# A change to a kernel

A Trainium2 kernel in raw Bass for eight cores. Each change is traced through the code before it is run; then its result is given, and at the end why.

## The inputs

From the reference program:

~~~python
kernel_name = 'mk_sandwich_d1_jaxref_2048_db4f90'
def setup_inputs(seed: int = 0):
    np.random.seed(seed)
    _w = jnp.asarray
    def _L0_attn_setup():
        import jax, jax.numpy as jnp
        import numpy as np
        N_HEADS = 32
        N_KV_HEADS = 8
        ROPE_THETA = 10000.0
        def _rope(x):
            B, S, H, D = x.shape
            inv_freq = 1.0 / ROPE_THETA ** (jnp.arange(0, D, 2, dtype=jnp.float32) / D)
            ang = jnp.arange(S, dtype=jnp.float32)[:, None] * inv_freq[None, :]
            cos = jnp.cos(ang)[None, :, None, :].astype(x.dtype)
            sin = jnp.sin(ang)[None, :, None, :].astype(x.dtype)
            x1 = x[..., 0::2]
            x2 = x[..., 1::2]
            r1 = x1 * cos - x2 * sin
            r2 = x1 * sin + x2 * cos
            return jnp.stack([r1, r2], axis=-1).reshape(B, S, H, D)
        key = jax.random.key(seed)
        ks = jax.random.split(key, 5)
        dim, kv_dim = (2048, 512)
        B, S = (2, 1024)
        s = 0.02
        return {'x': jax.random.normal(ks[0], (B, S, dim), dtype=jnp.float32), 'wq': jax.random.normal(ks[1], (dim, dim), dtype=jnp.float32) * s, 'wk': jax.random.normal(ks[2], (dim, kv_dim), dtype=jnp.float32) * s, 'wv': jax.random.normal(ks[3], (dim, kv_dim), dtype=jnp.float32) * s, 'wo': jax.random.normal(ks[4], (dim, dim), dtype=jnp.float32) * s}
    _L0_attn_in = _L0_attn_setup()
    def _L0_ffn_setup():
        import jax, jax.numpy as jnp
        import numpy as np
        @jax.custom_vjp
        def ste_sign(x):
            return jnp.sign(x)
        def _ste_fwd(x):
            return (jnp.sign(x), None)
        def _ste_bwd(_, g):
            return (g,)
        ste_sign.defvjp(_ste_fwd, _ste_bwd)
        D_MODEL = 2048
        D_HIDDEN = 8192
        key = jax.random.key(seed)
        k_x, k_up, k_dn = jax.random.split(key, 3)
        x = jax.random.normal(k_x, (2, 2048, D_MODEL), dtype=jnp.float32)
        up_weight = jax.random.normal(k_up, (D_HIDDEN, D_MODEL), dtype=jnp.float32) * 0.02
        down_weight = jax.random.normal(k_dn, (D_MODEL, D_HIDDEN), dtype=jnp.float32) * 0.02
        up_scale = jnp.ones((D_HIDDEN,), dtype=jnp.float32)
        down_scale = jnp.ones((D_MODEL,), dtype=jnp.float32)
        output_scale = jnp.ones((1,), dtype=jnp.float32)
        return {'x': x, 'up_weight': up_weight, 'down_weight': down_weight, 'up_scale': up_scale, 'down_scale': down_scale, 'output_scale': output_scale}
    _L0_ffn_in = _L0_ffn_setup()
    _d = {
        "L0_attn_x": _L0_attn_in["x"],
        "L0_attn_wq": _L0_attn_in["wq"],
        "L0_attn_wk": _L0_attn_in["wk"],
        "L0_attn_wv": _L0_attn_in["wv"],
        "L0_attn_wo": _L0_attn_in["wo"],
        "L0_ffn_up_weight": _L0_ffn_in["up_weight"],
        "L0_ffn_down_weight": _L0_ffn_in["down_weight"],
        "L0_ffn_up_scale": _L0_ffn_in["up_scale"],
        "L0_ffn_down_scale": _L0_ffn_in["down_scale"],
        "L0_ffn_output_scale": _L0_ffn_in["output_scale"],
    }
    _x0 = _d["L0_attn_x"]
    _d["L0_attn_x"] = jax.random.normal(jax.random.fold_in(jax.random.key(seed), 1), (2, 4096, 2048), dtype=_x0.dtype)
    del _x0
    return _d
~~~

## The kernel

This version passes the check below. Parts that the changes do not touch are left out, as marked.

~~~python
import numpy as np
from contextlib import ExitStack
import concourse.bass as bass
import concourse.mybir as mybir
from concourse.bass_utils import run_bass_kernel_spmd
F32 = mybir.dt.float32
BF16 = mybir.dt.bfloat16
AF = mybir.ActivationFunctionType
ALU = mybir.AluOpType
ENGINES = ("sync", "gpsimd", "tensor", "vector", "scalar")
KB = 1024
NT = 32
class Prog:
# ... lines 14 to 21 left out
    def sem(self, name):
        self.sems[name] = self.stack.enter_context(self.nc.semaphore(name))
        self.cnt[name] = 0
    def do(self, eng, fn, sig=None, inc=1):
# ... lines 26 to 31 left out
    def wait(self, eng, *toks):
        for tok in toks:
            if tok is None:
                continue
            sig, val = tok
            if val <= 0 or self.seen[eng].get(sig, 0) >= val:
                continue
            self.seen[eng][sig] = val
            self.buf[eng].append(("wait", sig, val))
    def now(self, sig):
        return (sig, self.cnt[sig])
    def v(self, fn):
        return self.do("vector", fn, "v")
    def s(self, fn):
        return self.do("scalar", fn, "s")
    def mm(self, out, lhsT, rhs, start, stop, sig=False):
        return self.do("tensor", lambda e: e.matmul(out, lhsT, rhs, start=start, stop=stop),
                       "t" if sig else None)
    def tr(self, out, in_, ident, sig=False):
        return self.do("tensor", lambda e: e.transpose(out, in_, ident), "t" if sig else None)
    def dma(self, eng, out, in_, sig):
        return self.do(eng, lambda e: e.dma_start(out=out, in_=in_), sig, 16)
    def flush(self):
        for eng in ENGINES:
# ... lines 56 to 68 left out
            {"sync": self.block.sync, "gpsimd": self.block.gpsimd, "tensor": self.block.tensor,
             "vector": self.block.vector, "scalar": self.block.scalar}[eng](body)
def build_nc():
# ... lines 72 to 79 stand in the diff
    ups = nc.dram_tensor("ups", [128, 64], F32, kind="ExternalInput")
    dns = nc.dram_tensor("dns", [1, 2048], F32, kind="ExternalInput")
    outsc = nc.dram_tensor("outsc", [1, 1], F32, kind="ExternalInput")
    csn = nc.dram_tensor("csn", [4096, 96], F32, kind="ExternalInput")
# ... lines 84 to 89 stand in the diff
    stack = ExitStack()
    with stack, nc.Block() as block:
        p = Prog(nc, block, stack)
# ... lines 93 to 99 stand in the diff
        epsb = at("epsb", 0.5, 1, F32)
        ebias = at("ebias", 0.5625, 1, F32)
        outs_sb = at("outs_sb", 0.625, 1, F32)
# ... lines 103 to 143 stand in the diff
        hid = [at("hida", Z + 48, 16 * 512, BF16), at("hidb", Z + 80, 16 * 512, BF16)]
        dacc = at("dacc", Z + 112, 8 * 2048, F32)
        sf_sb = at("sf_sb", Z + 176, 2048, F32)
        xr_lo = [at(f"xr_lo{i}", Z + kb, 2048, F32) for i, kb in enumerate((32, 40, 96, 104))]
        bst8 = at("bst8", 1.0625, 8 * 24, F32)
# ... lines 149 to 163 stand in the diff
            if t >= NT:
# ... lines 165 to 189 stand in the diff
        def ln_scalars(b, t_st):
            p.wait("vector", *t_st)
# ... lines 192 to 204 left out
        def front(t):
            if t >= NT:
                return
            b = t % 2
            p.wait("vector", t_x[t], bst_free[b])
            t_st = [p.v(lambda e, k=k: e.bn_stats(bst[b][:, k * 6:k * 6 + 6],
                                                  xb[b][:, k * 512:(k + 1) * 512])) for k in range(4)]
            ln_scalars(b, t_st)
            p.wait("scalar", t_x[t], xn_free[b])
            t_xn[t] = p.s(lambda e: e.activation(xn[b][:], xb[b][:], AF.Identity,
                                                 bias=mv[b][:, 4:5], scale=mv[b][:, 3:4]))
            bst_free[b] = t_xn[t]
# ... lines 217 to 223 stand in the diff
            b = t % 2
            own = t < 8
            toks = []
            for h in range(2):
                p.wait("tensor", t_xn[t], tp_free[h], t_id)
                t_tp = None
                for j in range(8):
                    ic = h * 8 + j
                    t_tp = p.tr(tpP[h][:, j * 128:(j + 1) * 128], xn[b][:, ic * 128:(ic + 1) * 128],
                                id_bf[:], sig=(j == 7))
                xn_free[b] = t_tp
# ... lines 235 to 393 stand in the diff
        ps2 = stack.enter_context(ExitStack())
        sc = [ps2.enter_context(nc.psum_tensor(f"sc{i}", [128, 1024], F32)) for i in range(3)]
# ... lines 396 to 402 stand in the diff
        t_pv = [None] * NS
        pv_free = [None]
        qt_used = {}
        now = [0]
        vec = [0.0]
        def s_mm(s):
            if s >= NS:
                return
            hf, pi, qs, k2 = steps[s]
            pp, j = pi // 4, pi % 4
            if k2 == 0 and qs == 0 and j == 0:
                for t in range(4 * hf, 4 * hf + 4):
# ... lines 415 to 421 stand in the diff
                    t_s[s] = p.mm(sc[s % 3][:, r * 512 + c * 256:r * 512 + c * 256 + 256],
                                  KT[64 * r:64 * r + 64, k0:k0 + 128],
                                  q_[64 * r:64 * r + 64, j * 512 + qs * 256:j * 512 + qs * 256 + 256],
                                  True, True, sig=(c == 1 and r == 1))
            qt_used[hf, pp] = t_s[s]
        def s_exp(s):
            if s >= NS:
                return
            p.wait("scalar", t_s[s], t_eb, t_pv[s - NE] if s >= NE else None)
            t_e[s] = p.s(lambda e: e.activation(ex[s % NE][:], sc[s % 3][:], AF.Exp,
                                                bias=ebias[:], scale=0.125))
        def s_pv(s):
            hf, pi, qs, k2 = steps[s]
            pp = pi // 4
            p.wait("tensor", t_e[s], t_ones, t_ones2)
            if k2 == 0:
# ... lines 438 to 444 stand in the diff
                        pv[:, r * 256:(r + 1) * 256], VT[:, o:o + 128],
# ... lines 446 to 449 left out
        t_ao = {}
        def s_norm(s):
            hf, pi, qs, k2 = steps[s]
# ... lines 453 to 470 stand in the diff
        def until(at_):
            while now[0] < at_ + 0.7:
                yield
        f_free = [None]
        t_wl = {}
        def load_blk(buf, dst, src, row, waits):
            t_wl[buf] = []
            for k in range(4):
                p.wait("gpsimd", *(waits[k] if waits else ()))
# ... lines 480 to 485 stand in the diff
            for ic in range(16):
# ... lines 487 to 519 stand in the diff
        xF_free = [None]
        yF_free = [None, None]
        bF_free = [None, None]
        xn2F_free = [None]
        t_x2T = [None] * 8
        t_n = [None] * 4
        def o_acc(t, q, grab):
# ... lines 527 to 529 left out
            p.wait("tensor", f_free[0])
            tk = None
            for ic in range(16):
                p.wait("tensor", t_wl["wf"][ic // 4], t_ao[0, ic])
                tk = p.mm(fP[:], aoT[0][:, ic * 512 + t * 128: ic * 512 + t * 128 + 128],
# ... lines 535 to 541 stand in the diff
            p.v(lambda e: e.tensor_copy(yF[b][:, q * 512:(q + 1) * 512], fP[:]))
            f_free[0] = p.v(lambda e: e.bn_stats(bst[b][:, q * 6:q * 6 + 6], fP[:]))
            yield from until(vec_busy(1.45))
        def o_scalars(b):
            p.wait("vector", p.now("v"))
# ... lines 547 to 554 left out
        def o_norm(t):
# ... lines 556 to 562 stand in the diff
            t_y = p.v(lambda e: e.tensor_scalar(y[:], y[:], mv[b][:, 3:4], mv[b][:, 4:5], ALU.mult, ALU.add))
            vec_busy(1.4)
# ... lines 565 to 580 left out
            vec_busy(2.8)
# ... lines 582 to 588 stand in the diff
            yield from until(vec_busy(1.5))
            t_n[t] = t_
        def o_turn(t):
            if t_n[t] is None or t_x2T[t] is not None:
                return
            for h in range(2):
                p.wait("tensor", t_n[t], f_free[0])
                t_tp = None
# ... lines 597 to 604 stand in the diff
                    bass.AP(xn2T[0], h * 8 * 512 + t * 128, [[16 * 512, 128], [512, 8], [1, 128]]),
# ... lines 606 to 623 stand in the diff
            load_panels(2, "wp2", [wo_free[0][3][0]])
            for t in (2, 3):
                while t_x2T[t] is None:
# ... lines 627 to 636 stand in the diff
            p.wait("gpsimd", *waits)
            for k in range(4):
                t_wp[q] = p.dma("gpsimd", wo_q[q][:, k * 2048:(k + 1) * 2048],
                                wo[q * 128:(q + 1) * 128, k * 2048:(k + 1) * 2048], sig)
# ... lines 641 to 643 left out
        fill = fills()
        for s in range(3):
            s_mm(s)
        s_exp(0)
# ... lines 648 to 653 stand in the diff
            s_exp(g + 3)
# ... lines 655 to 657 left out
                s_norm(g + 1)
# ... lines 659 to 665 stand in the diff
        ps3 = stack.enter_context(ExitStack())
# ... lines 667 to 669 left out
        t_xn2 = [None] * 8
# ... lines 671 to 679 left out
        def stage_w(n, k, sl, eng="sync"):
            src, row = (upw, (n // 8) * 4 + n % 8) if n % 8 < 4 else (dnw, (n // 8) * 4 + n % 8 - 4)
            p.wait(eng, stg_free[sl])
# ... lines 683 to 698 left out
        def wo_mm(t):
# ... lines 700 to 703 left out
            def one(q, ic):
                p.wait("tensor", *(t_wl["wf"] if q == 0 else [t_wp[q]]))
                p.wait("tensor", t_ao[1, ic])
# ... lines 707 to 721 left out
        def wo_ln(t):
# ... lines 723 to 747 left out
            p.wait("sync", t_xn2[t])
        def wo_turn(t):
            b = t % 2
            wT = woP[b].ap().bitcast(BF16)
            p.wait("tensor", t_xn2[t])
            for h in range(2):
# ... lines 754 to 760 left out
                p.wait("vector", t_tp)
# ... lines 762 to 766 left out
        p.wait("scalar", *att)
# ... lines 768 to 775 stand in the diff
        sign_w(0, 0, 0)
# ... lines 777 to 792 left out
        o_done = t_w[7][3]
# ... lines 794 to 797 left out
        t_da = {}
# ... lines 799 to 805 stand in the diff
        def up(n, hcl, s_):
            U = (n // 8) % 2
            hc = (n % 8) * 4 + hcl
            a = hc % 2
            tk = None
            p.wait("tensor", acc_free[U, a * 2 + s_])
            for ic in range(16):
                p.wait("tensor", t_sign[n, ic // 4])
                tk = p.mm(half[U][:, a * 1024 + s_ * 512: a * 1024 + (s_ + 1) * 512],
# ... lines 815 to 818 left out
            p.wait("vector", tk, t_ups, hid_free[s_])
# ... lines 820 to 824 left out
        def down(n, gr, i, j, bank=None):
# ... lines 826 to 828 left out
            if j == 0:
                p.wait("tensor", acc_free[hb, ib])
# ... lines 831 to 833 left out
        def fold(n, gr, i, t_g, bank=None):
# ... lines 835 to 884 left out
        p.wait("tensor", *t_x2T[0:4])
# ... lines 886 to 888 left out
        p.wait("sync", t_x2T[7])
# ... lines 890 to 894 left out
        p.wait("tensor", *t_x2T[4:8])
# ... lines 896 to 899 left out
        for qt in range(4):
            U = qt % 2
# ... lines 902 to 953 left out
        p.wait("sync", p.now("so"))
# ... lines 955 to 958 left out
    for pp in range(4):
# ... lines 960 to 966 left out
    csn = np.zeros((4096, 96), np.float32)
# ... lines 968 to 971 left out
def make_in_maps(L0_attn_x, L0_attn_wq, L0_attn_wk, L0_attn_wv, L0_attn_wo,
# ... lines 973 to 975 left out
    def rows(w):
        return np.ascontiguousarray(np.asarray(w).reshape(16, 128, 512).transpose(1, 0, 2)).reshape(128, 8192)
    wq_h = np.asarray(L0_attn_wq).reshape(2048, 32, 64)[:, heads].reshape(16, 128, 4, 512)
# ... lines 979 to 985 stand in the diff
        np.asarray(L0_ffn_down_weight).reshape(4, 512, 4, 16, 128).transpose(2, 0, 4, 3, 1)).reshape(2048, 8192)
    ups = np.ascontiguousarray(np.asarray(L0_ffn_up_scale).reshape(64, 128).T)
    in_maps = []
    for c in range(8):
# ... lines 990 to 996 stand in the diff
            "csn": _tables(qc),
# ... lines 998 to 1009 left out
~~~

## The check

Each version is built for the chip and then run in the instruction-level simulator with its race detector on. The run must end, and the outputs must be finite and agree with the reference within bounds. A version can fail by a data race, a semaphore race, a deadlock, NaN or inf, wrong values, a read of memory that it has not written, or a refusal by the build. The simulator fills memory that was never written with NaN and refuses most reads of bytes that still belong to an earlier tile.

## Change 1, to the kernel above

~~~diff
--- before.py
+++ after.py
@@ -72,8 +72,7 @@
     nc = bass.Bass("TRN2", target_bir_lowering=False)
     x = nc.dram_tensor("x", [4096, 2048], F32, kind="ExternalInput")
     wq = nc.dram_tensor("wq", [4 * 128, 8192], F32, kind="ExternalInput")
-    wk = nc.dram_tensor("wk", [128, 8192], F32, kind="ExternalInput")
-    wv = nc.dram_tensor("wv", [128, 8192], F32, kind="ExternalInput")
+    wkv = nc.dram_tensor("wkv", [2 * 128, 8192], F32, kind="ExternalInput")
     wo = nc.dram_tensor("wo", [4 * 128, 8192], F32, kind="ExternalInput")
     upw = nc.dram_tensor("upw", [2048, 8192], F32, kind="ExternalInput")
     dnw = nc.dram_tensor("dnw", [2048, 8192], F32, kind="ExternalInput")
@@ -84,6 +83,7 @@
     ident = nc.dram_tensor("ident", [128, 128], F32, kind="ExternalInput")
     out = nc.dram_tensor("out", [1024, 2048], F32, kind="ExternalOutput")
     xr2sp = nc.dram_tensor("xr2sp", [1024, 2048], F32, kind="Internal")
+    xsp = nc.dram_tensor("xsp", [24 * 128, 2048], BF16, kind="Internal")
     base = ((nc.sbuf_base + 63) // 64) * 64
     def at(name, kb, cols, dt, parts=128):
         return nc.alloc_sbuf_tensor_at(name, [parts, cols], dt, offset=base + int(kb * KB))
@@ -93,7 +93,7 @@
         for s in ("t", "v", "s", "x0", "x1", "cs0", "cs1", "cs2", "cs3", "cso", "c0", "c1", "g", "idl", "wql",
                   "wa0", "wa1", "wa2", "wa3", "wb0", "wb1", "wb2", "wb3", "wf0", "wf1", "wf2", "wf3",
                   "wp1", "wp2", "wp3", "sg0", "sg1", "sg2", "sg3",
-                  "xr0", "xr1", "xr2", "xr3", "sp0", "sp1", "sp2", "so"):
+                  "xr0", "xr1", "xr2", "xr3", "sp0", "sp1", "sp2", "so", "xs0", "xs1", "xs2", "rl0", "rl1"):
             p.sem(s)
         id_bf = at("id_bf", 0, 128, BF16)
         ups_sb = at("ups_sb", 0.25, 64, F32)
@@ -103,41 +103,43 @@
         bst = [at(f"bst{i}", 0.6875 + 0.125 * i, 24, F32) for i in range(2)]
         mv = [at(f"mv{i}", 0.9375 + 0.0625 * i, 8, F32) for i in range(2)]
         cs_own = at("cs_own", 1.0625, 8 * 96, F32)
-        kqF = at("kqF", 4.0625, 512, BF16)
-        Z = 5.125
+        Z = 4.125
         KT = at("KT", Z, 4 * 4096, BF16)
-        VT = at("VT", Z + 32, 32 * 768, BF16)
+        VT = at("VT", Z + 32, 4 * 32 * 192, BF16)
         xnT_own = at("xnT_own", Z + 80, 16 * 1024, BF16)
         aoT = [at(f"aoT{i}", Z + 128 + 16 * i, 16 * 512, BF16) for i in range(2)]
-        QTa = [at(f"QTa{i}", Z + 160 + 4 * i, 4 * 512, BF16) for i in range(2)]
-        QTb = [at(f"QTb{i}", Z + 168 + 4 * i, 4 * 512, BF16) for i in range(4)]
-        wstg = [at(f"wstg{i}", Z + 48 + 8 * i, 2048, F32) for i in range(4)]
-        wq0_sb = at("wq0_sb", Z + 64, 16 * 512, BF16)
-        wk_sb = at("wk_sb", Z + 112, 16 * 512, BF16)
-        wv_sb = at("wv_sb", Z + 128, 16 * 512, BF16)
-        xb = [at(f"xb{i}", Z + 144 + 8 * i, 2048, F32) for i in range(2)]
-        xn = [at(f"xn{i}", Z + 172 + 4 * i, 2048, BF16) for i in range(2)]
-        xnT_rg = [at(f"xnT_rg{i}", Z + 180 + 4 * i, 2048, BF16) for i in range(2)]
-        rpS = [at(f"rpS{i}", Z + 188 + 2 * i, 512, F32) for i in range(2)]
-        kqS = [at(f"kqS{i}", Z + 192 + i, 512, BF16) for i in range(4)]
-        cs_rg = [at(f"cs_rg{i}", Z + 196 + 0.375 * i, 96, F32) for i in range(4)]
+        QT = [[at(f"QT{h}{i}", Z + 160 + 8 * h + 4 * i, 4 * 512, BF16) for i in range(2)] for h in range(2)]
+        wstg = [at(f"wstg{i}", Z + kb, 2048, F32) for i, kb in enumerate((56, 64, 72, 184))]
+        wkv0 = at("wkv0", Z + 112, 16 * 512, BF16)
+        wq0 = [at(f"wq0_{i}", Z + 128 + 16 * i, 16 * 512, BF16) for i in range(2)]
+        xb = [at(f"xb{i}", Z + 16 + 8 * i, 2048, F32) for i in range(2)]
+        xn = [at(f"xn{i}", Z + 176 + 4 * i, 2048, BF16) for i in range(2)]
+        xnT_rg = [at(f"xnT_rg{i}", Z + 56 + 4 * i, 2048, BF16) for i in range(3)]
+        rpS = [at(f"rpS{i}", Z + 192 + 2 * i, 512, F32) for i in range(2)]
+        kS = [at(f"kS{i}", Z + 196 + 0.5 * i, 256, BF16) for i in range(2)]
+        qS = [at(f"qS{i}", Z + 197 + i, 512, BF16) for i in range(2)]
+        cs_rg = [at(f"cs_rg{i}", Z + 199 + 0.375 * i, 96, F32) for i in range(4)]
         wqA = at("wqA", Z + 112, 16 * 512, BF16)
-        wqB = at("wqB", Z + 144, 16 * 512, BF16)
+        W2 = at("W2", Z + 176, 16 * 512, BF16)
+        xnT_rl = [at(f"xnT_rl{i}", Z + 136 + 4 * i, 2048, BF16) for i in range(2)]
+        rpF = [at(f"rpF{i}", Z + 152 + 2 * i, 512, F32) for i in range(2)]
+        kqF = at("kqF", Z + 156, 512, BF16)
+        kF = at("kF", Z + 157, 256, BF16)
+        cs_f = [at(f"cs_f{i}", Z + 158 + 0.375 * i, 96, F32) for i in range(2)]
         NE = 4
-        ex = [at(f"ex{i}", Z + 184 + 2 * i, 1024, BF16) for i in range(NE)]
-        nsA = at("nsA", Z + 192, 512, F32)
-        den = at("den", Z + 196, 256, F32)
-        rpF = [at(f"rpF{i}", Z + 198 + 2 * i, 512, F32) for i in range(2)]
+        ex = [at(f"ex{i}", Z + 192 + 2 * i, 1024, BF16) for i in range(NE)]
+        nsA = at("nsA", Z + 200, 512, F32)
+        den = at("den", Z + 202, 256, F32)
         wo0 = at("wo0", Z + 80, 16 * 512, BF16)
         xn2T = [at("xn2Ta", Z + 96, 16 * 512, BF16), at("xn2Tb", Z + 32, 16 * 512, BF16)]
         yF = [at(f"yF{i}", Z + 112 + 8 * i, 2048, F32) for i in range(2)]
-        xresF = at("xresF", 1.0625, 1024, F32)
-        xn2F = at("xn2F", Z + 198, 2048, BF16)
+        xn2F = at("xn2F", Z + 160, 2048, BF16)
+        xresF = at("xresF", Z + 164, 1024, F32)
         wo_q = [wo0, at("wo1", Z + 112, 16 * 512, BF16), at("wo2", Z + 128, 16 * 512, BF16),
-                at("wo3", Z + 160, 16 * 512, BF16)]
+                at("wo3", Z + 176, 16 * 512, BF16)]
         yb = [at(f"yb{i}", Z + 8 * i, 2048, F32) for i in range(2)]
-        xres = [at(f"xres{i}", Z + 184 + 8 * i, 2048, F32) for i in range(2)]
-        xn2 = [at(f"xn2_{i}", Z + 176 + 4 * i, 2048, BF16) for i in range(2)]
+        xres = [at("xres0", Z + 160, 2048, F32), at("xres1", Z + 192, 2048, F32)]
+        xn2 = [at(f"xn2_{i}", Z + 168 + 4 * i, 2048, BF16) for i in range(2)]
         pan = [at("pan0", Z + 16, 16 * 512, BF16), at("pan1", Z, 16 * 512, BF16)]
         stg_kb = [64, 72, 184, 192]
         stg = [at(f"stg{i}", Z + stg_kb[i], 2048, F32) for i in range(4)]
@@ -149,15 +151,15 @@
         mv8 = at("mv8", 2.0, 8 * 8, F32)
         ps0 = stack.enter_context(ExitStack())
         tpP = [ps0.enter_context(nc.psum_tensor(f"tpP{i}", [128, 1024], BF16)) for i in range(2)]
-        kP = [ps0.enter_context(nc.psum_tensor(f"kP{i}", [128, 512], F32)) for i in range(2)]
-        vP = [ps0.enter_context(nc.psum_tensor(f"vP{i}", [128, 512], F32)) for i in range(2)]
-        qP = ps0.enter_context(nc.psum_tensor("qP", [128, 512], F32))
+        kvP = [ps0.enter_context(nc.psum_tensor(f"kvP{i}", [128, 512], F32)) for i in range(2)]
+        qP = [ps0.enter_context(nc.psum_tensor(f"qP{i}", [128, 512], F32)) for i in range(2)]
         ktP = ps0.enter_context(nc.psum_tensor("ktP", [128, 512], BF16))
+        qtP = ps0.enter_context(nc.psum_tensor("qtP", [128, 512], BF16))
         t_eb = p.v(lambda e: e.memset(ebias[:], -20.0))
         t_eps = p.v(lambda e: e.memset(epsb[:], 1e-5))
         t_id = p.dma("gpsimd", id_bf[:], ident[:], "idl")
         t_ones = p.do("gpsimd", lambda e: e.memset(
-            bass.AP(VT, 64, [[32 * 768, 128], [192, 40], [1, 64]]), 1.0), "g")
+            bass.AP(VT, 64, [[32 * 768, 128], [192, 64], [1, 64]]), 1.0), "g")
         t_x = [None] * NT
         xb_free = [None, None]
         def load_x(t):
@@ -165,25 +167,21 @@
                 return
             p.wait("sync", xb_free[t % 2])
             t_x[t] = p.dma("sync", xb[t % 2][:], x[t * 128:(t + 1) * 128, :], "x%d" % (t % 2))
-        stg_use = [None] * 4
-        def load_w(src, k):
-            p.wait("sync", stg_use[k])
-            return p.dma("sync", wstg[k][:], src[:, k * 2048:(k + 1) * 2048], "sg%d" % k)
-        def cast_w(dst, k, t_l):
-            eng = "vector" if k % 2 == 0 else "scalar"
+        def load_w(k):
+            return p.dma("sync", wstg[k][:], wkv[0:128, k * 2048:(k + 1) * 2048], "sg%d" % k)
+        def cast_w(k, t_l, eng):
             p.wait(eng, t_l)
-            if k % 2 == 0:
-                tok = p.v(lambda e: e.tensor_copy(dst[:, k * 2048:(k + 1) * 2048], wstg[k][:]))
-            else:
-                tok = p.s(lambda e: e.copy(dst[:, k * 2048:(k + 1) * 2048], wstg[k][:]))
-            stg_use[k] = tok
-            return tok
+            d = wkv0[:, k * 2048:(k + 1) * 2048]
+            if eng == "scalar":
+                return p.s(lambda e: e.copy(d, wstg[k][:]))
+            return p.v(lambda e: e.tensor_copy(d, wstg[k][:]))
         load_x(0)
         t_cso = p.dma("scalar", cs_own[:].rearrange("p (t c) -> p t c", c=96),
                       csn.ap()[0:1024, :].rearrange("(t p) c -> p t c", p=128), "cso")
         t_ups = p.dma("scalar", ups_sb[:], ups[:], "c0")
-        l_wk = [load_w(wk, k) for k in range(4)]
+        l_w = [load_w(k) for k in range(2)]
         load_x(1)
+        l_w += [load_w(k) for k in range(2, 4)]
         bst_free = [None, None]
         t_xn = [None] * NT
         xn_free = [None, None]
@@ -217,7 +215,8 @@
             xb_free[b] = t_xn[t]
         tp_free = [None, None]
         t_ev = [None] * NT
-        rg_free = [None, None]
+        rg_free = [None] * 3
+        t_xs = [None] * NT
         def turn(t):
             if t >= NT:
                 return
@@ -235,159 +234,149 @@
                 if own:
                     dst = bass.AP(xnT_own, h * 8 * 1024 + t * 128, [[16 * 1024, 128], [1024, 8], [1, 128]])
                 else:
-                    dst = xnT_rg[b][:, h * 1024:(h + 1) * 1024].rearrange("p (i c) -> p i c", c=128)
-                p.wait("scalar", t_tp, None if own else rg_free[b])
+                    dst = xnT_rg[t % 3][:, h * 1024:(h + 1) * 1024].rearrange("p (i c) -> p i c", c=128)
+                p.wait("scalar", t_tp)
+                if not own:
+                    p.wait("scalar", rg_free[t % 3], t_xs[t - 3], *t_w0)
                 tp_free[h] = p.s(lambda e, h=h, dst=dst: e.copy(
                     dst, tpP[h][:].rearrange("p (i c) -> p i c", c=128)))
                 toks.append(tp_free[h])
             t_ev[t] = toks
+        def spill(t):
+            if 8 <= t < NT:
+                p.wait("sync", *t_ev[t])
+                t_xs[t] = p.dma("sync", xsp[(t - 8) * 128:(t - 7) * 128, :], xnT_rg[t % 3][:], "xs%d" % (t % 3))
         cs_free = [None] * 4
         rp_free = [None]
-        kq_free = [None] * 4
-        kqF_free = [None]
-        def rope(src, cs, cso, dst, dst_free, rp, t_src, t_cs):
+        def rope(src, n, cs, cso, dst, dst_free, rp, t_src, t_cs):
             row = cs.shape[1]
-            cosA = bass.AP(cs, cso, [[row, 128], [0, 8], [1, 32], [0, 2]])
-            sinA = bass.AP(cs, cso + 32, [[row, 128], [0, 8], [2, 32], [1, 2]])
-            swap = bass.AP(src, 1, [[512, 128], [64, 8], [2, 32], [-1, 2]])
+            h = n // 64
+            cosA = bass.AP(cs, cso, [[row, 128], [0, h], [1, 32], [0, 2]])
+            sinA = bass.AP(cs, cso + 32, [[row, 128], [0, h], [2, 32], [1, 2]])
+            col = src[1]
+            swap = bass.AP(src[0], col + 1, [[512, 128], [64, h], [2, 32], [-1, 2]])
             p.wait("vector", t_src, t_cs, rp_free[0])
-            p.v(lambda e: e.tensor_tensor(rp[0][:].rearrange("p (h f q) -> p h f q", h=8, q=2),
-                                          src[:].rearrange("p (h f q) -> p h f q", h=8, q=2), cosA, ALU.mult))
-            t_b = p.v(lambda e: e.tensor_tensor(rp[1][:].rearrange("p (h f q) -> p h f q", h=8, q=2),
+            p.v(lambda e: e.tensor_tensor(rp[0][:, 0:n].rearrange("p (h f q) -> p h f q", h=h, q=2),
+                                          src[0][:, col:col + n].rearrange("p (h f q) -> p h f q", h=h, q=2),
+                                          cosA, ALU.mult))
+            t_b = p.v(lambda e: e.tensor_tensor(rp[1][:, 0:n].rearrange("p (h f q) -> p h f q", h=h, q=2),
                                                 swap, sinA, ALU.mult))
             p.wait("vector", t_b, dst_free)
-            rp_free[0] = p.v(lambda e: e.tensor_add(dst[:], rp[0][:], rp[1][:]))
+            rp_free[0] = p.v(lambda e: e.tensor_add(dst[:, 0:n], rp[0][:, 0:n], rp[1][:, 0:n]))
             return t_b, rp_free[0]
-        t_k = [None] * NT
-        t_v = [None] * NT
+        def flip(src, n, dst, t_src, pool, pool_free):
+            p.wait("tensor", t_src, pool_free)
+            t_f = None
+            for j in range(n // 128):
+                t_f = p.tr(pool[:, j * 128:(j + 1) * 128], src[:, j * 128:(j + 1) * 128], id_bf[:],
+                           sig=(j == n // 128 - 1))
+            p.wait("vector", t_f)
+            return t_f, p.v(lambda e: e.tensor_copy(dst, pool[:, 0:n].rearrange("p (j c) -> p j c", c=128)))
+        def kt_dst(blk, t):
+            return bass.AP(KT, blk * 8192 + t * 128, [[4 * 4096, 128], [4096, 2], [1, 128]])
+        def vt_dst(blk, t):
+            return bass.AP(VT, blk * 12288 + t * 192, [[32 * 768, 128], [6144, 2], [128, 2], [1, 64]])
+        def qt_dst(b, t):
+            return bass.AP(QT[t // 4][b % 2], (t % 4) * 128, [[4 * 512, 128], [512, 4], [1, 128]])
+        t_kv = [None] * NT
         t_rk = [None] * NT
-        k_free = [None, None]
-        v_free = [None, None]
+        kv_free = [[None, None], [None, None]]
+        kS_free = [None, None]
         kt_free = [None]
         t_csr = [None] * NT
+        t_kt = [None, None]
+        t_vt = [None, None]
         def xnT_of(t, ic):
             if t < 8:
                 return xnT_own[:, ic * 1024 + t * 128: ic * 1024 + t * 128 + 128]
-            return xnT_rg[t % 2][:, ic * 128:(ic + 1) * 128]
-        def k_mm(t):
+            return xnT_rg[t % 3][:, ic * 128:(ic + 1) * 128]
+        def kv_mm(t):
             b = t % 2
-            p.wait("tensor", k_free[b])
+            p.wait("tensor", *kv_free[b])
             for ic in range(16):
-                p.wait("tensor", t_ev[t][ic // 8], t_wk[ic // 4])
-                t_k[t] = p.mm(kP[b][:], xnT_of(t, ic), wk_sb[:, ic * 512:(ic + 1) * 512],
-                              ic == 0, ic == 15, sig=(ic == 15))
-        def v_mm(t):
+                p.wait("tensor", t_ev[t][ic // 8], t_w0[ic // 4])
+                t_kv[t] = p.mm(kvP[b][:], xnT_of(t, ic), wkv0[:, ic * 512:(ic + 1) * 512],
+                               ic == 0, ic == 15, sig=(ic == 15))
+            rg_free[t % 3] = t_kv[t]
+        def kv_out(t):
             b = t % 2
-            p.wait("tensor", v_free[b])
-            for ic in range(16):
-                p.wait("tensor", t_wv[ic // 4])
-                t_v[t] = p.mm(vP[b][:], xnT_of(t, ic), wv_sb[:, ic * 512:(ic + 1) * 512],
-                              ic == 0, ic == 15, sig=(ic == 15))
-            rg_free[b] = t_v[t]
-        def v_ev(t):
-            b = t % 2
-            p.wait("scalar", t_v[t])
-            if t >= 10:
-                p.wait("scalar", *stg_use)
-            if t >= 21:
-                p.wait("scalar", t_q0[7])
-            v_free[b] = p.s(lambda e: e.copy(
-                bass.AP(VT, t * 768, [[32 * 768, 128], [192, 4], [128, 2], [1, 64]]),
-                vP[b][:].rearrange("p (g a c) -> p g a c", g=4, a=2)))
-        def k_rope(t):
             if t < 8:
-                t_b, t_rk[t] = rope(kP[t % 2], cs_own, t * 96, kqS[t % 2], kq_free[t % 2], rpS, t_k[t], t_cso)
+                t_b, t_rk[t] = rope((kvP[b], 0), 256, cs_own, t * 96, kS[b], kS_free[b], rpS, t_kv[t], t_cso)
             else:
-                t_b, t_rk[t] = rope(kP[t % 2], cs_rg[t % 4], 0, kqS[t % 2], kq_free[t % 2], rpS, t_k[t], t_csr[t])
+                t_b, t_rk[t] = rope((kvP[b], 0), 256, cs_rg[t % 4], 0, kS[b], kS_free[b], rpS, t_kv[t], t_csr[t])
                 cs_free[t % 4] = t_b
-            k_free[t % 2] = t_b
+            t_vt[0] = p.v(lambda e: e.tensor_copy(
+                vt_dst(0, t), kvP[b][:, 256:512].rearrange("p (g a c) -> p g a c", g=2, a=2)))
+            kv_free[b] = [t_b, t_vt[0]]
         def load_cs(t):
             if t < 8 or t >= NT:
                 return
             p.wait("sync", cs_free[t % 4])
             t_csr[t] = p.dma("sync", cs_rg[t % 4][:], csn[t * 128:(t + 1) * 128, :], "cs%d" % (t % 4))
-        def flip(src, dst_aps, t_src, pool, pool_free):
-            p.wait("tensor", t_src, pool_free)
-            t_f = None
-            for j in range(4):
-                t_f = p.tr(pool[:, j * 128:(j + 1) * 128], src[:, j * 128:(j + 1) * 128], id_bf[:], sig=(j == 3))
-            p.wait("vector", t_f)
-            return t_f, p.v(lambda e: e.tensor_copy(
-                dst_aps, pool[:, 0:512].rearrange("p (j c) -> p j c", c=128)))
         def k_flip(t):
-            kq_free[t % 2], kt_free[0] = flip(
-                kqS[t % 2], bass.AP(KT, t * 128, [[4 * 4096, 128], [4096, 4], [1, 128]]), t_rk[t], ktP, kt_free[0])
-        t_q0 = [None] * 8
-        t_rq0 = [None] * 8
-        q_free = [None]
+            kS_free[t % 2], kt_free[0] = flip(kS[t % 2], 256, kt_dst(0, t), t_rk[t], ktP, kt_free[0])
+            t_kt[0] = kt_free[0]
+        t_q0 = [None] * 16
+        t_rq0 = [None] * 16
+        q_free = [None, None]
+        qS_free = [None, None]
+        qt_free = [None]
         t_qt = {}
-        def qt_dst(b, t):
-            q_ = QTa[b % 2] if t < 4 else QTb[b]
-            return bass.AP(q_, (t % 4) * 128, [[4 * 512, 128], [512, 4], [1, 128]])
-        def q0_mm(t):
-            p.wait("tensor", t_wq0, q_free[0])
+        def q0_mm(i):
+            b, t = i // 8, i % 8
+            p.wait("tensor", t_wq0[b], q_free[i % 2])
             for ic in range(16):
-                t_q0[t] = p.mm(qP[:], xnT_own[:, ic * 1024 + t * 128: ic * 1024 + t * 128 + 128],
-                               wq0_sb[:, ic * 512:(ic + 1) * 512], ic == 0, ic == 15, sig=(ic == 15))
-        def q0_rope(t):
-            q_free[0], t_rq0[t] = rope(qP, cs_own, t * 96, kqS[2 + t % 2], kq_free[2 + t % 2], rpS, t_q0[t], t_cso)
-        def q0_flip(t):
-            kq_free[2 + t % 2], kt_free[0] = flip(kqS[2 + t % 2], qt_dst(0, t), t_rq0[t], ktP, kt_free[0])
-            t_qt[0, t] = kt_free[0]
+                t_q0[i] = p.mm(qP[i % 2][:], xnT_own[:, ic * 1024 + t * 128: ic * 1024 + t * 128 + 128],
+                               wq0[b][:, ic * 512:(ic + 1) * 512], ic == 0, ic == 15, sig=(ic == 15))
+        def q0_rope(i):
+            q_free[i % 2], t_rq0[i] = rope((qP[i % 2], 0), 512, cs_own, (i % 8) * 96, qS[i % 2], qS_free[i % 2],
+                                           rpS, t_q0[i], t_cso)
+        def q0_flip(i):
+            qS_free[i % 2], qt_free[0] = flip(qS[i % 2], 512, qt_dst(i // 8, i % 8), t_rq0[i], qtP, qt_free[0])
+            t_qt[i // 8, i % 8] = qt_free[0]
+        for t in range(8, 12):
+            load_cs(t)
+        t_wq0 = []
+        for b in range(2):
+            for k in range(4):
+                tok = p.dma("gpsimd", wq0[b][:, k * 2048:(k + 1) * 2048],
+                            wq[b * 128:(b + 1) * 128, k * 2048:(k + 1) * 2048], "wql")
+            t_wq0.append(tok)
+            if b == 0:
+                p.wait("gpsimd", tok)
         front(0)
-        t_wk = [cast_w(wk_sb, k, l_wk[k]) for k in range(4)]
+        load_x(2)
         turn(0)
-        load_x(2)
-        l_wv = [load_w(wv, k) for k in range(4)]
+        t_w0 = [cast_w(k, l_w[k], ("vector", "scalar")[k % 2]) for k in range(4)]
         front(1)
         load_x(3)
-        for t in range(8, 12):
-            load_cs(t)
-        k_mm(0)
-        turn(1)
-        k_rope(0)
-        front(2)
-        k_mm(1)
-        k_flip(0)
-        turn(2)
-        k_rope(1)
-        k_mm(2)
-        k_flip(1)
-        t_wv = [cast_w(wv_sb, k, l_wv[k]) for k in range(4)]
-        k_rope(2)
-        load_x(4)
-        front(3)
-        turn(3)
-        for t in range(2):
-            v_mm(t)
-            v_ev(t)
-        load_x(5)
-        p.wait("gpsimd", *stg_use)
-        for k in range(4):
-            t_wq0 = p.dma("gpsimd", wq0_sb[:, k * 2048:(k + 1) * 2048], wq[0:128, k * 2048:(k + 1) * 2048], "wql")
-        for t in range(2, NT):
+        qi = 0
+        for t in range(NT):
             front(t + 2)
             load_x(t + 4)
-            if t >= 3:
+            if t == 0:
+                kv_mm(0)
+                turn(1)
+            else:
                 turn(t + 1)
-                k_mm(t)
-            if t >= 3:
+                kv_mm(t)
+            spill(t + 1)
+            if t >= 1:
                 k_flip(t - 1)
-            if 9 <= t < 17:
-                q0_flip(t - 9)
-            v_mm(t)
-            if t >= 3:
-                k_rope(t)
-            if t >= 8:
-                load_cs(t + 4)
-            v_ev(t)
-            if 8 <= t < 16:
-                q0_mm(t - 8)
-                q0_rope(t - 8)
+            if qi >= 1:
+                q0_flip(qi - 1)
+            kv_out(t)
+            load_cs(t + 4 if t >= 8 else 0)
+            if t >= 8 and qi < 16 and t % 3 != 2:
+                q0_mm(qi)
+                q0_rope(qi)
+                qi += 1
         k_flip(NT - 1)
-        p.wait("gpsimd", t_q0[7])
+        if qi == 16 and (1, 7) not in t_qt:
+            q0_flip(15)
+        p.wait("gpsimd", p.now("s"), p.now("t"), p.now("xs0"), p.now("xs1"), p.now("xs2"))
         t_ones2 = p.do("gpsimd", lambda e: e.memset(
-            bass.AP(VT, 40 * 192 + 64, [[32 * 768, 128], [192, 88], [1, 64]]), 1.0), "g")
+            bass.AP(VT, 64 * 192 + 64, [[32 * 768, 128], [192, 64], [1, 64]]), 1.0), "g")
         stage1 = (p.now("v"), p.now("s"), p.now("t"))
         p.wait("tensor", *stage1)
         ps0.close()
@@ -396,7 +385,8 @@
         pv = ps2.enter_context(nc.psum_tensor("pv", [128, 512], F32))
         fP = ps2.enter_context(nc.psum_tensor("fP", [128, 512], F32))
         fT = fP.ap().bitcast(BF16)
-        steps = [(hf, pi, qs, k2) for hf in range(2) for pi in range(16) for qs in range(2) for k2 in range(16)]
+        steps = [(hf, pi, qs, k2) for blk in range(2) for hf in range(2) for pi in range(8 * blk, 8 * blk + 8)
+                 for qs in range(2) for k2 in range(16)]
         NS = len(steps)
         t_s = [None] * NS
         t_e = [None] * NS
@@ -415,7 +405,8 @@
                     p.wait("tensor", t_qt[pp, t])
             if s >= 3:
                 p.wait("tensor", t_e[s - 3])
-            q_ = QTa[pp % 2] if hf == 0 else QTb[pp]
+                p.wait("tensor", t_kt[pp // 2], t_vt[pp // 2])
+            q_ = QT[hf][pp % 2]
             for c in range(2):
                 for r in range(2):
                     k0 = pp * 4096 + (2 * k2 + c) * 128
@@ -438,7 +429,7 @@
                 p.wait("tensor", pv_free[0])
             for c in range(2):
                 for r in range(2):
-                    o = (2 * k2 + c) * 768 + pp * 192 + 64 * r
+                    o = pp * 6144 + (2 * k2 + c) * 192 + 64 * r
                     first = k2 == 0 and c == 0
                     last = k2 == 15 and c == 1
                     t_pv[s] = p.do("tensor", lambda e, o=o, r=r, c=c, first=first, last=last: e.matmul(
@@ -453,18 +444,28 @@
             p.wait("vector", t_pv[s], ns_free[0])
             t_a = p.v(lambda e: e.tensor_copy(nsA[:], pv[:]))
             pv_free[0] = t_a
+            vec_busy(0.8)
+            behind.append(s_divide(t_a, hf, pi, qs))
+        def s_divide(t_a, hf, pi, qs):
+            yield
             p.wait("vector", t_a)
             p.v(lambda e: e.tensor_copy(den[0:64, :], nsA[64:128, 0:256]))
             t_d = p.v(lambda e: e.tensor_copy(den[64:128, :], nsA[0:64, 256:512]))
+            vec_busy(0.7)
+            yield
             p.wait("vector", t_d)
             t_r = p.v(lambda e: e.reciprocal(den[:], den[:]))
+            vec_busy(1.8)
+            yield
+            yield
             p.wait("vector", t_r)
             lo = pi * 512 + qs * 256
             p.v(lambda e: e.tensor_tensor(aoT[hf][0:64, lo:lo + 256], nsA[0:64, 0:256], den[0:64, :], ALU.mult))
             ns_free[0] = p.v(lambda e: e.tensor_tensor(
                 aoT[hf][64:128, lo:lo + 256], nsA[64:128, 256:512], den[64:128, :], ALU.mult))
             t_ao[hf, pi] = ns_free[0]
-            vec[0] = max(vec[0], now[0]) + 4.2
+            vec_busy(0.8)
+        behind = []
         def vec_busy(us):
             vec[0] = max(vec[0], now[0] + 0.5) + us
             return vec[0]
@@ -480,6 +481,10 @@
                 t_wl[buf].append(p.dma("gpsimd", dst[:, k * 2048:(k + 1) * 2048],
                                        src[row * 128:(row + 1) * 128, k * 2048:(k + 1) * 2048],
                                        "%s%d" % (buf, k)))
+        kqF_free = [None]
+        kF_free = [None]
+        h_free = [None, None]
+        cf_free = [None, None]
         def q_tile(b, t, buf, w_sb):
             p.wait("tensor", f_free[0])
             tk = None
@@ -487,33 +492,92 @@
                 p.wait("tensor", t_wl[buf][ic // 4])
                 tk = p.mm(fP[:], xnT_own[:, ic * 1024 + t * 128: ic * 1024 + t * 128 + 128],
                           w_sb[:, ic * 512:(ic + 1) * 512], ic == 0, ic == 15, sig=(ic == 15))
-                yield
-            t_b, t_r = rope(fP, cs_own, t * 96, kqF, kqF_free[0], rpF, tk, t_cso)
+                yield 1
+            t_b, t_r = rope((fP, 0), 512, cs_own, t * 96, kqF, kqF_free[0], rpF, tk, t_cso)
             yield from until(vec_busy(2.1))
-            if t < 4 and b >= 2:
-                yield from until(128 * (b - 1))
-                p.wait("vector", qt_used[0, b - 2])
-            kqF_free[0], f_free[0] = flip(kqF, qt_dst(b, t), t_r, fT, t_b)
+            yield from until(256 * (t // 4) + 128 * (b - 1))
+            p.wait("vector", qt_used[t // 4, b - 2])
+            kqF_free[0], f_free[0] = flip(kqF, 512, qt_dst(b, t), t_r, fT, t_b)
             t_qt[b, t] = f_free[0]
+            print('q',b,t,now[0],end='; ')
             yield from until(vec_busy(0.5))
             return tk
+        def kv_fill():
+            rl_free = [None, None]
+            t_rl = [None] * NT
+            t_cf = [None] * NT
+            s1 = (p.now("t"), p.now("v"), p.now("s"))
+            def reload_cs(t):
+                if t >= NT:
+                    return
+                p.wait("sync", *s1)
+                p.wait("sync", cf_free[t % 2])
+                t_cf[t] = p.dma("sync", cs_f[t % 2][:], csn[t * 128:(t + 1) * 128, :], "cs%d" % (t % 2))
+            def reload(t):
+                if t < NT:
+                    p.wait("sync", rl_free[t % 2], t_xs[t])
+                    t_rl[t] = p.dma("sync", xnT_rl[t % 2][:], xsp[(t - 8) * 128:(t - 7) * 128, :],
+                                    "rl%d" % (t % 2))
+            p.wait("vector", *[p.now("xs%d" % k) for k in range(3)])
+            load_blk("wb", W2, wkv, 1, [s1] * 4)
+            load_blk("wa", wqA, wq, 2, [s1] * 4)
+            reload_cs(0)
+            reload_cs(1)
+            reload(8)
+            reload(9)
+            yield from until(12)
+            tv = None
+            for t in range(NT):
+                a = t % 2
+                for part, hb in ((0, a), (1, 1 - a)):
+                    p.wait("tensor", h_free[hb], t_rl[t], f_free[0])
+                    tk = None
+                    for ic in range(16):
+                        p.wait("tensor", t_wl["wb"][ic // 4])
+                        lhs = (xnT_own[:, ic * 1024 + t * 128: ic * 1024 + t * 128 + 128] if t < 8
+                               else xnT_rl[a][:, ic * 128:(ic + 1) * 128])
+                        tk = p.mm(fP[:, hb * 256:(hb + 1) * 256], lhs,
+                                  W2[:, ic * 512 + part * 256:ic * 512 + part * 256 + 256],
+                                  ic == 0, ic == 15, sig=(ic == 15))
+                        yield 0.5
+                    if part == 0:
+                        cf_free[a], t_r = rope((fP, hb * 256), 256, cs_f[a], 0, kF, kF_free[0], rpF, tk, t_cf[t])
+                        rdy = vec_busy(1.3)
+                    else:
+                        if t >= 8:
+                            rl_free[a] = tk
+                        p.wait("vector", tk)
+                        t_vt[1] = h_free[hb] = p.v(lambda e, t=t, hb=hb: e.tensor_copy(
+                            vt_dst(1, t), fP[:, hb * 256:(hb + 1) * 256].rearrange(
+                                "p (g a c) -> p g a c", g=2, a=2)))
+                        rv = vec_busy(0.5)
+                reload_cs(t + 2)
+                if t + 2 >= 10:
+                    reload(t + 2)
+                yield from until(rdy)
+                kF_free[0], h_free[a] = flip(kF, 256, kt_dst(1, t), t_r, fT[:, a * 512:(a + 1) * 512], cf_free[a])
+                t_kt[1] = h_free[a]
+                yield 0.25
+                vec_busy(0.4)
+                yield from until(rv)
+            kv_done[0] = tk
+            print('kv end',now[0])
+            f_free[0] = h_free[0]
+            p.wait("tensor", h_free[1])
+        kv_done = [None]
         def q_fill():
-            s1 = [(p.now("t"), p.now("v"), p.now("s"))] * 4
-            load_blk("wa", wqA, wq, 1, s1)
-            load_blk("wb", wqB, wq, 2, s1)
-            yield from until(16)
-            for t in range(0, 4):
-                tk = yield from q_tile(1, t, "wa", wqA)
-            load_blk("wa", wqA, wq, 3, [(tk,)] * 4)
-            for t in (4, 0, 1, 2, 3, 5, 6):
-                yield from q_tile(2, t, "wb", wqB)
+            yield from kv_fill()
+            load_blk("wb", W2, wq, 3, [(kv_done[0],)] * 4)
             for t in range(0, 8):
-                tk = yield from q_tile(3, t, "wa", wqA)
-            load_blk("wa", wqA, wq, 1, [(tk,)] * 4)
-            yield from q_tile(2, 7, "wb", wqB)
-            for t in range(4, 8):
-                tk = yield from q_tile(1, t, "wa", wqA)
+                yield from q_tile(2, t, "wa", wqA)
+            for t in range(0, 8):
+                tk = yield from q_tile(3, t, "wb", W2)
             wo_free[0] = [(tk,)] * 4
+            load_blk("wf", wo0, wo, 0, wo_free[0])
+            load_panels(3, "wp3", [tk])
+            t_qdone[0] = p.now("v")
+            yield from until(768)
+        t_qdone = [None]
         wo_free = [None]
         t_x2 = [None] * 8
         t_sp = [None] * 8
@@ -535,7 +599,7 @@
                           wo0[:, ic * 512:(ic + 1) * 512], ic == 0, ic == 15, sig=(ic == 15 or (grab and ic % 4 == 3)))
                 if grab and ic % 4 == 3:
                     wo_free[0][ic // 4] = (tk,)
-                yield
+                yield 1
             while t >= 2 and t_n[t - 2] is None:
                 yield
             p.wait("vector", tk, yF_free[b], bF_free[b], t_sp[t - 2] if t >= 2 else None)
@@ -556,7 +620,7 @@
             b = t % 2
             y = yF[b]
             def load_xh(c):
-                p.wait("sync", xF_free[0], t_xn[NT - 1], t_qt[1, 7])
+                p.wait("sync", xF_free[0], t_xn[NT - 1], qt_used[0, 3])
                 return p.dma("sync", xresF[:], x[t * 128:(t + 1) * 128, c * 1024:(c + 1) * 1024], "x0")
             t_xr = load_xh(0)
             yield from o_scalars(b)
@@ -582,7 +646,7 @@
             yield from o_scalars(b)
             while t >= 1 and t_x2T[t - 1] is None:
                 yield
-            p.wait("vector", xn2F_free[0])
+            p.wait("vector", xn2F_free[0], qt_used[0, 2])
             t_ = p.v(lambda e: e.tensor_scalar(xn2F[:], y[:], mv[b][:, 3:4], mv[b][:, 4:5], ALU.mult, ALU.add))
             bF_free[b] = t_
             yF_free[b] = t_
@@ -597,8 +661,8 @@
                 for j in range(8):
                     t_tp = p.tr(fT[:, j * 128:(j + 1) * 128], xn2F[:, (h * 8 + j) * 128:(h * 8 + j + 1) * 128],
                                 id_bf[:], sig=(j == 7))
-                    if j == 3:
-                        yield
+                    if j % 4 == 3:
+                        yield 1
                 xn2F_free[0] = t_tp
                 p.wait("vector", t_tp)
                 f_free[0] = p.v(lambda e, h=h: e.tensor_copy(
@@ -606,18 +670,16 @@
                     fT[:, 0:1024].rearrange("p (i c) -> p i c", c=128)))
                 yield from until(vec_busy(1.0))
             t_x2T[t] = f_free[0]
-        behind = []
+            print('x2T',t,now[0],end='; ')
         def o_fill():
             for a in (0, 2):
                 for q in range(4):
-                    load_blk("wf", wo0, wo, q, wo_free[0])
-                    if a == 2 and q == 2:
-                        load_panels(3, "wp3", [qt_used[1, 1]])
-                    if a == 0 and q == 0:
-                        yield from until(now[0] + 14)
+                    if a or q:
+                        load_blk("wf", wo0, wo, q, wo_free[0])
                     wo_free[0] = [None] * 4
                     for t in (a, a + 1):
                         yield from o_acc(t, q, t == a + 1)
+                        print("acc",t,q,now[0])
                         if q == 3:
                             behind.append(o_norm(t))
             load_blk("wf", wo0, wo, 0, wo_free[0])
@@ -627,10 +689,16 @@
                     yield
                     yield from o_turn(t)
             load_panels(1, "wp1", [t_n[2], t_n[3], t_sp[2], t_sp[3]])
+        credit = [0.0]
         def step():
-            next(fill, None)
+            credit[0] = min(credit[0] + 1.5, 2.0)
+            while credit[0] > 0:
+                c = next(fill, None)
+                if c is None:
+                    break
+                credit[0] -= c
             for g in list(behind):
-                if next(g, 1):
+                if next(g, 1) == 1:
                     behind.remove(g)
         t_wp = [None] * 4
         def load_panels(q, sig, waits):
@@ -648,6 +716,9 @@
         s_exp(1)
         for g in range(0, NS, 2):
             now[0] = g
+            while g + 4 >= NS // 2 and kv_done[0] is None:
+                now[0] += 1
+                step()
             s_mm(g + 3)
             s_mm(g + 4)
             s_exp(g + 2)
@@ -659,7 +730,7 @@
             step()
             now[0] = g + 1
             step()
-        while t_x2T[3] is None:
+        while t_x2T[3] is None or behind:
             now[0] += 1
             step()
         ps2.close()
@@ -768,8 +839,9 @@
         p.wait("vector", *att)
         stage_w(0, 0, 0)
         stage_w(0, 1, 1)
+        p.wait("sync", t_x2T[3], xF_free[0])
         load_res(4)
-        p.wait("sync", t_ao[1, 15], xn2F_free[0])
+        p.wait("sync", t_ao[1, 15])
         load_res(5)
         wo_mm(4)
         wo_ln(4)
@@ -799,7 +871,7 @@
         t_bn = {}
         xr_tok = {}
         hid_free = [None, None]
-        p.wait("sync", t_sp[6], t_sp[7], t_xn2[6], t_xn2[7])
+        p.wait("sync", o_done, t_sp[6], t_sp[7], t_xn2[6], t_xn2[7])
         p.wait("scalar", t_x2[6], t_x2[7])
         load_panel(1)
         t_outs = p.dma("sync", outs_sb[:], bass.AP(outsc, 0, [[0, 128], [1, 1]]), "c1")
@@ -979,7 +1051,9 @@
     wq_h = np.ascontiguousarray(wq_h.transpose(2, 1, 0, 3)).reshape(512, 8192)
     wo_h = np.asarray(L0_attn_wo).reshape(32, 64, 2048)[heads].reshape(16, 128, 4, 512)
     wo_h = np.ascontiguousarray(wo_h.transpose(2, 1, 0, 3)).reshape(512, 8192)
-    wk_h, wv_h = rows(L0_attn_wk), rows(L0_attn_wv)
+    wkv_h = np.concatenate([rows(np.concatenate([np.asarray(L0_attn_wk)[:, 256 * h:256 * h + 256],
+                                                 np.asarray(L0_attn_wv)[:, 256 * h:256 * h + 256]], axis=1))
+                            for h in range(2)])
     upl = np.ascontiguousarray(
         np.asarray(L0_ffn_up_weight).reshape(16, 512, 16, 128).transpose(0, 3, 2, 1)).reshape(2048, 8192)
     dnl = np.ascontiguousarray(
@@ -990,7 +1064,7 @@
         b, qc = c // 4, c % 4
         in_maps.append({
             "x": np.ascontiguousarray(np.roll(np.asarray(L0_attn_x[b]), -qc * 1024, axis=0)),
-            "wq": wq_h, "wk": wk_h, "wv": wv_h, "wo": wo_h,
+            "wq": wq_h, "wkv": wkv_h, "wo": wo_h,
             "upw": upl, "dnw": dnl, "ups": ups,
             "dns": np.asarray(L0_ffn_down_scale).reshape(1, 2048),
             "outsc": np.asarray(L0_ffn_output_scale).reshape(1, 1),
~~~

### Trace

1. The diff, in order.
 - Inputs: `wk`, `wv` become `wkv` [256, 8192]. New DRAM `xsp`; new semaphores `xs0..2`, `rl0`, `rl1`.
 - SBUF: `Z` 5.125 to 4.125, `VT` split per group, `QT`, `xb`, `xnT_rg` (3), `W2`, `xnT_rl`, `rpF`, `kF`, `cs_f`, `ex`, `nsA`, `wo3`, `xn2F`, `xres` moved.
 - PSUM in stage 1: two `kvP`, two `qP`, `ktP`, `qtP` beside two `tpP`.
 - Stage 1: head half 0 of K and V, sixteen `q0` tiles, spill of normalized tiles to `xsp`.
 - Stage 2: `steps` ordered by `blk`, a deferred `s_divide`, `kv_fill` for head half 1 through halves of `fP`, credit-paced `step`.
 - Tail: waits for `load_res` and for panels; host packing of `wkv`.

2. Space. `cs_own` ends at 1.0625 + 3 = 4.0625, below Z = 4.125. The highest buffer is `den`, ending at Z + 203 = 207.125 KB. The old `rpF[1]` ended at 5.125 + 202 = 207.125 KB. The end is unchanged.
 PSUM in stage 1 is 2 + 2 + 2 + 1 + 1 = 8 banks. Stage 2 is 3 × 2 + `pv` + `fP` = 8 banks.

3. Do stage 1 aliases collide? `xb` covers Z+16..32, the groups 2 and 3 of `KT`; `kt_dst(0, t)` reaches only groups 0 and 1, Z..Z+16. `xnT_rg` covers Z+56..68, over `wstg[0]` and `wstg[1]`; for t ≥ 8 `p.wait("scalar", rg_free[t % 3], t_xs[t - 3], *t_w0)` covers the casts, the slot's last matmul and its spill. First ring tile t=8: `rg_free[2]` is t_kv[5], `t_xs[5]` is None. t=11 waits t_kv[8] and t_xs[8]. t=31 waits t_kv[28] and t_xs[28].
 The first ones memset writes within 64 strips of 192, 24576 bytes, Z+32..56. The second, Z+56..80, waits for `s`, `t` and the three `xs` counts. Closed.

4. Are the sixteen Q tiles all made? The condition `t % 3 != 2` from t=8 gives t = 9, 10, 12, 13, 15, 16, 18, 19, 21, 22, 24, 25, 27, 28, 30, 31, which is 16. On a skipped trip such as t=11 `q0_flip(1)` runs, and at t=12 it runs again on unchanged `qS[1]`, writing the same values. `q0_flip(15)` follows the loop. The `wql` count reaches 64, is waited on by gpsimd, then 128. Closed.

5. Could `s_mm` look up a missing `t_qt`? NS = 1024. Groups 0 and 1 take steps 0..511, group 2 of half 0 takes 512..639, group 3 takes 640..767. `s_mm(512)` is called at g=508.
 A tile of `kv_fill` spends 32 × 0.5 + 0.25 credits at 1.5 per step: eleven steps, then one step blocked in `until(rv)`, so about 12. Thirty-two tiles from step 13 end near 397, plus delays from the norm work. A `q_tile` takes about 16 steps, so `t_qt[2, 3]` appears roughly 62 steps later, near 460 to 480. The last of group 3's first four comes near 590 to 610, before g=636. The margin is estimated rather than exact. `qt_used[0, 0]` and `qt_used[0, 1]` exist and are final past 128.7 and 256.7.

6. Do stage 2 aliases hold? `xnT_rl` at Z+136..144 lies on `aoT[0]` for pi 8..15, first written after step 512; `kv_done` must be set by then, and vector has waited for the last V matmul. `rpF`, `kqF`, `kF`, `cs_f` at Z+152..158.75 lie on `aoT[1]` for pi 8..15, first written after step 768; the Q fill ends before that. `xn2F` and `xresF` lie on `QT[0]` and wait for `qt_used[0, 2]` and `qt_used[0, 3]`. `W2` loads wait for `s1`. `wo3` on `W2` waits for the last Q matmul.

7. `fP` is one bank: [128, 512] F32 is 2048 bytes. `kv_fill` puts two products in it: `for part, hb in ((0, a), (1, 1 - a))`, output `fP[:, hb * 256:(hb + 1) * 256]`.
 Does the second `start` damage the first sum? For t=0 the K group in columns 0..255 is complete at ic=15 before V starts in 256..511. Clearing bits leaves data, and K is not accumulated further. Numerically this closes.

8. Who reads the bank meanwhile? For t=0, a=0: after K's sixteenth matmul, `rope((fP, 0), 256, ...)` makes vector wait for `tk`, then read `fP` columns 0..255 twice, on all 128 partitions. The tensor queue goes on to part 1 with `p.wait("tensor", h_free[hb], t_rl[t], f_free[0])`, hb=1. `h_free[1]` is None, `t_rl[0]` is None, and `f_free[0]` starts as None. None is the token `cf_free[0]` that the rope returns.
 The V matmuls therefore write columns 256..511 with nothing ordering them against the vector reads of columns 0..255. The byte ranges are disjoint, so an overlap check by address alone would not object; the bank is the same in all four quadrants.

9. Does some other wait separate them? The `s_mm` and `s_pv` calls interleaved on tensor wait for exp results, for `pv_free` and for K, V and Q tokens. `pv_free[0]` is a vector token only at the start of a query group, every 16 steps, and is no wait on this rope. The generator `yield 0.5` changes issue order only; `until(rdy)` stands after V's matmuls. The tensor wait on `cf_free[a]` comes in `flip`, again after all sixteen V matmuls.
 A middle trip, t=9, a=1: K in half 1, V in half 0. V waits for `h_free[0]`, set by tile 8's K flip copy, and for `t_rl[9]`; the rope reads of half 1 stay unordered with it. The last trip t=31 has the same form.

10. The reverse direction: tile 0's K flip copy reads `fT[:, 0:512]`, the bytes of half 0, and sets `h_free[0]`. Tile 1's K group goes to half 1 and waits for `h_free[1]`, the earlier V copy. Its matmuls may write the bank while vector copies the flip out. A second unordered pair per tile.

11. What does this mean for the chip? The Trainium skill's PSUM page says that TensorE writing and VectorE reading one bank and quadrant at once raises `PSUM_COLLISION`, disjoint columns included, and that guards belong to bank and quadrant rather than address. Raw code carries its own semaphores, so no dependency is added. In `q_tile`, by contrast, the flip waits for `t_b` before touching `fP`, and the next tile waits for `f_free[0]`.

12. Tail. `stg[2]` at Z+184 now lies on `wo3`, and `sf_sb` at Z+176 too; `p.wait("sync", o_done, ...)` orders sync panels after the last output projection. The load of `sf_sb` is left out. `xres[1]` on `ex` waits for `t_ao[1, 15]`. The host columns 256h..256h+255 of K then V match `part * 256`.

13. Weighing. Aliases, counts and packing hold; fill pacing has a modest margin. The fault met first is in `kv_fill`: from its first tile, V matmuls write the bank of `fP` while the rope reads its other half, and no token orders them. The forecast is a PSUM bank conflict in stage 2; a pass would need the race check to look at bytes only.

Verdict before the run: it fails with a data race (chance of passing: 24 in 100).

### Result

The version failed with a data race.

~~~text
PsumBankConflict: PSUM bank conflict (core 0): DVE READ(fP) and the earlier PE WRITE(fP) both use PSUM bank 7, partitions 0-31, and nothing orders them: the earlier instruction is PE instruction #1630 and engine DVE is only synchronized with PE instructions through #1608.
Prior Instruction I-2745 :  PE Matmult out=[dt.float32@fP_set+256:[[512, 128], [1, 256]]] in=[dt.bfloat16@W2_88_set+2816:[[8192, 128], [1, 256]], dt.bfloat16@xnT_own_56_set+5120:[[16384, 128], [1, 128]]] start_tensor_calc=False stop_tensor_calc=False tile_size=(128, 128) tile_position=(0, 0) 
Current Instruction I-19346 : DVE TensorTensor out=[dt.float32@rpF0_91_set:[[512, 128], [1, 256]]] in=[dt.float32@fP_set:[[512, 128], [1, 256]], dt.float32@cs_f0_95_set:[[96, 128], [0, 4], [1, 32], [0, 2]]] op=AluOpType.mult  update:S[v]++1
~~~

## Trying a fix

Step 8 found it: the PE write `fP_set+256`, with `W2` at 2816 and `xnT_own` at 5120, is tile 0's V matmul ic=5; the DVE read is the rope's. Step 10's pair needs ordering too, as does V's copy against the flip's transposes. Tensor must wait bank-wide.

~~~diff
--- before.py
+++ after.py
@@ -531,5 +531,5 @@
                 a = t % 2
                 for part, hb in ((0, a), (1, 1 - a)):
-                    p.wait("tensor", h_free[hb], t_rl[t], f_free[0])
+                    p.wait("tensor", *h_free, cf_free[a], t_rl[t], f_free[0])
                     tk = None
                     for ic in range(16):
@@ -556,5 +556,5 @@
                     reload(t + 2)
                 yield from until(rdy)
-                kF_free[0], h_free[a] = flip(kF, 256, kt_dst(1, t), t_r, fT[:, a * 512:(a + 1) * 512], cf_free[a])
+                kF_free[0], h_free[a] = flip(kF, 256, kt_dst(1, t), t_r, fT[:, a * 512:(a + 1) * 512], h_free[1 - a])
                 t_kt[1] = h_free[a]
                 yield 0.25
~~~

Tensor now waits for the rope's reads before V, for V's copy before the transposes, and for the flip's copy before the next K. Vector already waits for each product. Every added token is issued earlier, so no cycle arises; space, counts and issue order stay. The remaining risk is a fault further into stage 2 or in the rearranged tail that this stop hid, so a pass is likely but not sure. Chance of passing: 77 in 100.

The patched version failed with a data race.

~~~text
RaceCondition: Single-core race (core 0)
WRITE(xresF_109) without proper synchronization with prior op WRITE(xresF_109) that updates x0 to 288, but this WRITE only waited on x0 >= 272. Both are SDMA packets (numbered per (queue, engine) ring, over the whole run, in the order their producers registered them): prior is packets on HWDGE queue of SP (qSPDynamicHW) engines 0,1,2,3,4,5,6,7,8,9,10,11,12,13,14,15 (#141 on engine 0); current is packets on HWDGE queue of SP (qSPDynamicHW) engines 0,1,2,3,4,5,6,7,8,9,10,11,12,13,14,15 (#142 on engine 0): same ring (engine 0), but no packet from #141 up to (not including) #142 carries DMB or WB, [cut]
[cut]
~~~

### A second try, on top of the first

The first fault is gone, and one that it hid now shows; the message is cut. Sixteen even tiles leave `x0` at 256, so 272 and 288 are tile 0's two `load_xh` halves and the current WRITE is likely tile 1's first. `o_fill` appends `o_norm(t)` to `behind`, where two run together. The credit in `step` lets `o_acc(1, 3)` finish while `o_norm(0)` has loaded its second half but not used it. `o_norm(1)` then calls `load_xh(0)` with `xF_free[0]` still naming the read of the first half. The repair must hold `o_norm(t)` until its predecessor has issued its last use of `xresF`. Waiting for `t_n[t - 1]` gives that; a wait on the DMA count alone would leave the vector read unordered.

~~~diff
--- before.py
+++ after.py
@@ -623,4 +623,6 @@
                 p.wait("sync", xF_free[0], t_xn[NT - 1], qt_used[0, 3])
                 return p.dma("sync", xresF[:], x[t * 128:(t + 1) * 128, c * 1024:(c + 1) * 1024], "x0")
+            while t >= 1 and t_n[t - 1] is None:
+                yield
             t_xr = load_xh(0)
             yield from o_scalars(b)
~~~

Once `t_n[t - 1]` is set, `xF_free[0]` names the last read of the predecessor, so the next load follows both it and the earlier write. No new cycle of generators arises: the same norm already waits later for `t_x2T[t - 1]`, which requires `t_n[t - 1]`. The final loop drains whatever is delayed. Buffers and counts stay. A further fault in the tail could still be hidden, and the left-out lines of `o_norm` carry some risk. Chance of passing: 73 in 100.

The patched version passed the check.

The last run confirms that holding `o_norm(t)` for `t_n[t - 1]` removes the second race. The patched version was not run on a chip. Together the patches cure both faults, giving up the overlap of V's matmuls with K's rope and of neighbouring norms. The hold also delays `o_scalars(b)`, more than `xresF` needs. That `t_n[t - 1]` follows the last read of `xresF`, and that the credit pacing set the race off, rest on left-out lines. No run tested either hunk of the first try alone.

## Why change 1 failed

For the first fault the deciding rule is that of the message and of the Trainium skill's PSUM page: TensorE writes and VectorE reads are kept apart by bank and quadrant, not by column. Before the change `fP` held one 512-column product at a time; the flip waited for the rope's `t_b` and the next tile for `f_free[0]`.

For the second, the rule is that a free token protects only against the uses already issued when it is read. `xresF` is one buffer for all the norms, and `xF_free[0]` says nothing of a half that is loaded but whose reader is not yet issued. The printed lines before the change had no explicit hold between the norms of tiles 0 and 1 here; only the pacing could keep them apart.

A chip would be harmed by the first fault if the accesses overlap: that page reports `PSUM_COLLISION`, even at disjoint columns, with wrong read data. The second could harm it too: nothing orders the next tile's load after the earlier write of `xresF`, which the same ring does not order either, or after the read of that half. This kernel was not run on one.

The trace in hindsight. Steps 8 and 9 decided the first fault, and the first message bears them out. Step 10 gives one span too wide: `flip` is called with n = 256, so its copy reads only `fT[:, 0:256]`, the first half of the slice `fT[:, 0:512]` passed to it; the bank is the same and the hazard stands. Its second pair also follows from the code, and in the patched version the next K group waits for both entries of `h_free`. The trace did not name the flip's transposes beside the V copy, which the first try ordered too.

The first result settles the doubt in steps 8 and 13 whether bytes alone are compared: banks are. The trace missed the second fault. Step 6 checked `xresF` against `QT[0]` but not against its own reuse by the next norm, and step 13 then counted the aliases as sound. Step 1 had listed the credit-paced `step`, yet steps 5 and 6 followed pacing only for the K, V and Q fill. The estimate of step 5 was not measured, though the passing run shows that no `t_qt` was missing when it was looked up. Step 12 leans on left-out panel loads.

To carry over. When a raw Bass change splits one PSUM bank into halves with a free token each, check that every TensorE write to either half is ordered against every VectorE access to that bank in the same quadrants, in both directions, since disjoint columns do not separate them. When it changes the pacing of generators that share one buffer, check that a free token is read only after the previous user has issued its last use.
